# A change to a kernel

A Trainium2 kernel in raw Bass. Each change is traced through the code before it is run; then its result is given, and at the end why.

## The inputs

From the reference program:

~~~python
kernel_name = 'mk_xattn_ffn_d2_seqx_r4_43a457'
~~~

The reference program's inputs, by name, type and shape:

~~~text
x: float32 [16, 256, 256]
ctx_1024: float32 [16, 256, 256]
L0_xattn_igate_w: float32 [8, 768]
L0_xattn_igate_b: float32 [8]
L0_xattn_fgate_w: float32 [8, 768]
L0_xattn_fgate_b: float32 [8]
L0_xattn_ln_scale: float32 [256]
L0_ffn_gate_w: float32 [16, 256]
L0_ffn_Wg: float32 [16, 512, 256]
L0_ffn_Wu: float32 [16, 512, 256]
L0_ffn_Wd: float32 [16, 256, 512]
L0_ffn_Ws_g: float32 [512, 256]
L0_ffn_Ws_u: float32 [512, 256]
L0_ffn_Ws_d: float32 [256, 512]
L1_ffn_Wg: float32 [256, 8]
L1_ffn_bg: float32 [8]
L1_ffn_W1: float32 [8, 256, 1024]
L1_ffn_b1: float32 [8, 1024]
L1_ffn_W2: float32 [8, 1024, 256]
L1_ffn_b2: float32 [8, 256]
L1_ffn_gamma: float32 [256]
L1_ffn_beta: float32 [256]
~~~

## The kernel

This version passes the check below. Parts that the changes do not touch are left out, as marked.

~~~python
import numpy as np
import concourse.bass as bass
from concourse import mybir
from contextlib import ExitStack
FP = mybir.dt.float32
BF = mybir.dt.bfloat16
U32 = mybir.dt.uint32
I32 = mybir.dt.int32
FR = mybir.dt.float32r
ALU = mybir.AluOpType
ACT = mybir.ActivationFunctionType
AX = mybir.AxisListType
B, S, D, NH = 16, 256, 256, 8
N = B * S
E0, F0, CAP = 16, 512, 32
E1, H1 = 8, 1024
# ... lines 17 to 19 left out
EPS = 1e-5
# ... lines 21 to 23 left out
class Sig:
    def __init__(self, sem):
        self.sem, self.n, self.end, self.at = sem, 0, 0, {}
    def up(self, *key, by=1):
        self.n += by
        self.at[key] = self.n
        return self.sem, by
    def of(self, *key):
        if not self.end:
            return self.sem, 1
        return self.sem, self.at[key]
    def all(self):
        return self.sem, self.end or 1
# ... lines 37 to 50 left out
    def of(self, *use):
        return self.got.get(use, self.banks[0].t)
# ... lines 53 to 59 left out
def build(nc, A, out):
    ctx = ExitStack()
    with ctx:
        sigs = []
        def sig(name):
            s = Sig(ctx.enter_context(nc.semaphore(name)))
            sigs.append(s)
            return s
        def ring(name, n):
            return [sig(f"{name}{i}") for i in range(n)]
# ... lines 70 to 73 left out
        dACC = dram("dACC", [N, D])
# ... lines 75 to 87 left out
            def sb(self, name, shape, dt=FP):
                return self.st.enter_context(nc.sbuf_tensor(name, shape, dt))
            def ring(self, name, n, shape, dt=FP):
                return [self.sb(f"{name}{i}", shape, dt) for i in range(n)]
        def rows(b):
            return slice(256 * b, 256 * b + 256)
        def by_chunk(t):
            return t.rearrange("(c p) d -> p c d", p=128)
        def to_all(a, n):
            return a.rearrange("(a n) -> a n", a=1).to_broadcast([128, n])
        G = Mem()
        ctx.enter_context(G.st)
        ident = G.sb("ident", [128, 128])
        ones = G.sb("ones", [128, 256])
        hm4 = G.sb("hm4", [128, 4])
        tri = G.sb("tri", [128, 128])
        stri = G.sb("stri", [128, 128])
# ... lines 105 to 110 stand in the diff
        gw = M1.sb("gw", [128, 2, 4, 32])
        gb = M1.sb("gb", [128, 2])
        lns = M1.sb("lns", [128, D])
        rw = M1.sb("rw", [128, 2, E0])
# ... lines 115 to 280 left out
            def up(p, f, m):
                if p or f:
                    pe.wait_ge(*(a_ffn.of("gelu", *prev(p, f)) if m == 0 else v_ffn.of("gf", *prev(p, f))))
                if f == 0 and m == 0:
                    pe.wait_ge(*v_tail.of(2 * p + 1, "Hl"))
                    if p == 0:
                        pe.wait_ge(*v_w.of("ws", 2))
                n = 0
                for w, x in ((wsh, Hh), (wsh, Hl), (wsl, Hh)):
                    for k in range(2):
                        ins = pe.matmul(banks[4 + m].t[:, :], w[:, m, 512 * k + 128 * f:512 * k + 128 * f + 128],
                                        x[p % 2][:, k, :], start=n == 0, stop=n == 5)
                        n += 1
                ins.then_inc(*pe_ffn.up("up", p, f, m))
# ... lines 295 to 402 left out
        def dve_stage1(v):
# ... lines 404 to 422 left out
            def forget_1(g):
                v.wait_ge(*pe_prep.of("gate", g))
                if g == 0:
                    v.wait_ge(*small_ld.all())
                bank = misc.of("gate", g)
                v.tensor_scalar(r_z[:, :], bank[:, 256:512], gb[:, 1:2], None, ALU.add).then_inc(*v_prep.up("z0", g))
                v.tensor_scalar(r_ig[:, :], bank[:, 0:256], gb[:, 0:1], None, ALU.add).then_inc(*v_prep.up("rows", g))
# ... lines 430 to 527 left out
            def gate_up(p, f):
# ... lines 529 to 532 left out
                v.tensor_tensor(gf[:, :], gs[f % 2][:, :], banks[5].t[:, :], ALU.mult).then_inc(*v_ffn.up("gf", p, f))
            def add_down(p, tt):
                sum_down(v, p, tt)
            def route_max(r):
# ... lines 537 to 542 left out
                v.tensor_tensor(l3, l3, sm1[:, :].unsqueeze(2).to_broadcast([128, 16, E0]), ALU.subtract).then_inc(*v_rt.up("sub", r))
            def route_prob(r):
# ... lines 545 to 548 left out
                v.reciprocal(sm1[:, :], sm1[:, :]).then_inc(*v_rt.up("rec", r))
                v.wait_ge(*v_rt.of("rec", r))
                v.tensor_tensor(l3, l3, sm1[:, :].unsqueeze(2).to_broadcast([128, 16, E0]), ALU.mult).then_inc(*v_rt.up("prob", r))
# ... lines 552 to 583 left out
            def gate_weights():
                v.wait_ge(*gw_ld.all())
# ... lines 586 to 588 left out
            def other_weights():
                v.wait_ge(*rw_ld.all())
# ... lines 591 to 693 left out
        def act_stage1(a):
# ... lines 695 to 699 left out
            def forget_log(g):
# ... lines 701 to 703 left out
                a.activation(r_l[:, :], r_l[:, :], ACT.Ln, bias=ones[:, 0:1]).then_inc(*a_prep.up("ln", g))
            def forget_exp(g):
# ... lines 706 to 708 left out
                a.activation(r_wf[:, 128:256], r_nM[:, 128:256], ACT.Exp, bias=r_M[:, 127:128]).then_inc(*a_prep.up("wf", g))
            def cols_copy(g):
# ... lines 711 to 717 left out
                a.activation(cols[g % 2][:, 2:4, :], bank[:, 256:512].rearrange("p (i t) -> p i t", i=2), ACT.Identity,
                             scale=R32, bias=epsc[:, 0:1]).then_inc(*a_prep.up("cols", g, 0))
# ... lines 720 to 729 left out
            def decay(b, c):
# ... lines 731 to 738 left out
                for h in range(NH):
                    col = 32 * (b % 4) + h
                    ins = a.activation(Dm[b % 2][:, c, h, :], MB[b % 2][:, h, 128 * c:128 * c + 128], ACT.Exp,
                                       bias=cols[b // 4 % 2][:, c, col:col + 1])
# ... lines 743 to 778 left out
            for s in STEPS1:
# ... lines 780 to 819 left out
                else:
# ... lines 821 to 832 left out
                    if s == -3:
                        for m in range(3):
                            a.wait_ge(*ws_ld.all())
# ... lines 836 to 847 left out
                        q_copy(q)
        def pool_stage1(g):
            g.memset(ident[:, :], 0.0).then_inc(*const_g.up("id0"))
# ... lines 851 to 856 stand in the diff
                ins = g.memset(V[b][:, :, :, 32:33], 1.0)
            ins.then_inc(*const_g.up("V1"))
            g.wait_ge(*const_g.of("ones"))
# ... lines 860 to 870 left out
            def rsqrt(s, sig_, what, b):
                g.tensor_scalar(s[:, :, 9:10], s[:, :, 7:8], EPS, None, ALU.add).then_inc(*sig_.up(what + "+", b))
                g.wait_ge(*sig_.of(what + "+", b))
                g.tensor_tensor(s[:, :, 8:9], s[:, :, 9:10], mhalf[:, :].unsqueeze(1).to_broadcast([128, 2, 1]),
                                ALU.pow).then_inc(*sig_.up(what, b))
# ... lines 876 to 878 left out
            def weigh_v(b):
# ... lines 880 to 883 left out
                g.tensor_tensor(wV[b % 2][:, :, :], V[b % 2][:, 0, :, :],
                                cols[b // 4 % 2][:, 4, heads(b)].unsqueeze(2).to_broadcast([128, 8, 33]), ALU.mult).then_inc(*g_att.up("wV", b))
# ... lines 886 to 932 left out
        def sp_stage1(sp):
            def x_in(b):
                if b >= 4:
                    sp.wait_ge(*pe_prep.of("q", b - 4))
                sp.dma_start(xp[b % 4][:, :, :], by_chunk(A["x"][rows(b), :])).then_inc(*xp_ld[b % 4].up(b, by=16))
# ... lines 938 to 942 left out
            def ctx_in(b):
                if b >= 2:
                    sp.wait_ge(*pe_att.of("KV", b - 2))
                sp.dma_start(cb[b % 2][:, :, :], by_chunk(A["ctx"][rows(b), :])).then_inc(*cb_ld[b % 2].up(b, by=16))
            def residual_in(b):
                if b >= 2:
                    sp.wait_ge(*v_tail.of(b - 2, "x1"))
                sp.dma_start(xr[b % 2][:, :, :], by_chunk(A["x"][rows(b), :])).then_inc(*xr_ld[b % 2].up(b, by=16))
# ... lines 951 to 961 left out
            def h_out(b):
                sp.wait_ge(*v_tail.of(b, "Ht"))
                sp.dma_start(by_chunk(dH[rows(b), :]), Ht[b % 2][:, :, :]).then_inc(*H_st[b % 2].up(b, by=16))
# ... lines 965 to 978 left out
            def acc_out(p, tt):
                r0 = 512 * p + 128 * tt
                sp.wait_ge(*v_ffn.of("ys", p, tt))
                sp.dma_start(dACC[r0:r0 + 128, :], ys[tt][:, :]).then_inc(*acc_st[tt].up(p, by=16))
# ... lines 983 to 1017 left out
            for s in (*acc_st, *H_st):
                sp.wait_ge(*s.all())
# ... lines 1020 to 1039 left out
        w1_ld = sig("w1_loaded")
# ... lines 1041 to 1054 left out
            def up(x, f, m):
                bank = banks[2 * m + f % 2]
                was = bank.take(*((a_ex, "gelu", x, f) if m == 0 else (v_ex, "gf", x, f)))
                if was:
                    pe.wait_ge(*was)
                if f == 0:
                    pe.wait_ge(*v_ex.of("w", x, m))
                if f == 0 and m == 0:
                    pe.wait_ge(*v_ex.of("xl", x, 3))
                n = 0
                for a_, b_ in ((ewh, xeh), (ewl, xeh), (ewh, xel)):
                    for k in range(2):
                        ins = pe.matmul(bank.t[:, :], a_[m][x % 2][:, 512 * k + 128 * f:512 * k + 128 * f + 128],
                                        b_[x % 2][:, k, :], start=n == 0, stop=n == 5)
                        n += 1
                ins.then_inc(*pe_ex.up("up", x, f, m))
# ... lines 1071 to 1096 left out
        def dve_stage2(v):
# ... lines 1098 to 1106 left out
            def gate_up(x, f):
                v.wait_ge(*a_ex.of("gelu", x, f))
                v.wait_ge(*pe_ex.of("up", x, f, 1))
                v.tensor_tensor(egf[f % 2][:, :], eg[f % 2][:, :], banks[2 + f % 2].t[:, :], ALU.mult).then_inc(*v_ex.up("gf", x, f))
# ... lines 1111 to 1119 left out
            for x in range(E0):
# ... lines 1121 to 1130 left out
                if x == 3:
                    v.wait_ge(*sl_g.of("rows"))
                    v.tensor_scalar(sli[:, :], sli[:, :], TS - 1, None, ALU.bitwise_and).then_inc(*v_sl.up("in tile"))
                    v.wait_ge(*v_sl.of("in tile"))
                    v.tensor_scalar(slz[:, :, 1:2].bitcast(I32), sli[:, :].unsqueeze(2), N, None, ALU.add).then_inc(*v_sl.up("empty"))
# ... lines 1136 to 1182 left out
        def pool_stage2(g):
# ... lines 1184 to 1197 left out
            for s in H_st:
                g.wait_ge(*s.all())
            gather(0)
            gather(1)
            for x in range(E0 + 1):
                if x + 2 < E0:
                    gather(x + 2)
                if x == 1:
                    g.memset(slz[:, :, :], 0.0)
                    g.iota(sli[:, :], [[1, 8]], base=0, channel_multiplier=8).then_inc(*sl_g.up("rows"))
# ... lines 1208 to 1217 left out
        def sp_stage2(sp):
# ... lines 1219 to 1221 left out
            for x in range(E0):
# ... lines 1223 to 1225 left out
                if x == 5:
                    sp.wait_ge(*v_sl.of("empty"))
                    sp.dma_start(dSL.rearrange("(k p j) e -> p k (j e)", p=128, j=8),
                                 slz[:, :, :].rearrange("p j e -> p (j e)").unsqueeze(1).to_broadcast([128, SLROWS // 1024, 128])
                                 ).then_inc(*init_st.up("slots", by=16))
                if x % 2 == 0:
                    sp.dma_start(W1[:, x // 2, :, :], A["W1"][x // 2].rearrange("(k p) f -> p k f", p=128)).then_inc(*w1_ld.up(x, by=16))
# ... lines 1233 to 1235 left out
        FULL, PARTS = 2 * N // TS, E1 - 1
# ... lines 1237 to 1241 left out
                ORDER.append(FULL + t // 4 - 1)
        FIRST = ORDER.index(FULL)
        M6 = Mem()
# ... lines 1245 to 1252 stand in the diff
        rt3 = M4.ring("rt3", 2, [128, 4, 4, 8])
        c3T = M4.ring("c3T", 2, [128, 2, 512])
        mask3 = M4.sb("mask3", [128, 3, 128])
        w1r = M4.sb("w1r", [128, 2, E1])
        bgr = M4.sb("bgr", [128, E1])
        zer = M4.sb("zer", [128, 2, D])
        io8 = M4.sb("io8", [128, 8], I32)
        io8f = M4.sb("io8f", [128, 8])
        ti = M4.sb("ti", [128, FULL], I32)
        t256 = M4.sb("t256", [128, FULL])
        S3 = M4.ring("S3", 6, [128, 3, 128])
        sm3 = M4.ring("sm3", 2, [128, 2, 4, 16])
        en = M4.sb("en", [128, B // 2, 4, 2, 16])
        lg3 = M4.ring("lg3", 2, [128, 4, 8])
        v8 = M4.sb("v8", [128, 4, 8])
# ... lines 1268 to 1274 stand in the diff
        lo, hi, ov, key, own, val = (Q3[n // 4][:, n % 4, :].rearrange("p (t x) -> p t x", x=8) for n in range(6))
        code = M4.sb("code", [128, VISITS])
        codi = M4.sb("codi", [128, VISITS], I32)
        top = M4.sb("top", [128, FULL])
        picked = [zT[n][:, :, :].rearrange("p k (j t) -> p (k j) t", j=2) for n in range(2)]
        ln_ld, beta_st = sig("final_w_loaded"), sig("beta_added")
# ... lines 1281 to 1288 stand in the diff
        v_r3, c3_g = sig("dve_top2"), sig("pool_tables")
        sb3, qb3, tb3 = in_turn(banks[0:2]), in_turn(banks[2:4]), in_turn(banks[4:6])
        PAIRS = B // 2
        STEPS = range(PAIRS + 2)
        def at(j):
            return j if 0 <= j < PAIRS else None
        def chunks(b):
            return slice(2 * (b % 2), 2 * (b % 2) + 2)
        def pair_rows(j):
            return slice(512 * j, 512 * j + 512)
        def of_z(j):
            return sm3[j % 2][:, 0:2 if j >= 2 and at(j + 2) is not None else 1, :, :]
        def of_x(j):
            return sm3[j % 2][:, 1:2, :, :]
        def pe_stage3(pe):
            def own_scores(b):
                bank, was = sb3.take((b,), v_l1, "S", b)
# ... lines 1306 to 1315 left out
            def attend(b):
# ... lines 1317 to 1319 left out
                pe.wait_ge(*a_l1.of("Q", b))
                pe.wait_ge(*v_l1.of("S", b))
# ... lines 1322 to 1325 left out
            def z_transposed(b):
# ... lines 1327 to 1329 left out
                pe.wait_ge(*a_l1.of("z", b))
# ... lines 1331 to 1336 left out
            def logits(j):
# ... lines 1338 to 1340 left out
                if j == 0:
                    pe.wait_ge(*r3_ld.all())
                for c in range(4):
                    if c % 2 == 0:
                        pe.wait_ge(*a_l1.of("zT", 2 * j + c // 2))
# ... lines 1346 to 1378 left out
            pe.matmul(banks[6].t[:, 0:8], ones[:, 0:128], before[(PAIRS - 1) % 2][:, :, 4], start=True, stop=True).then_inc(*pe_l1.up("n"))
        def dve_stage3(v):
# ... lines 1381 to 1384 left out
            def mask_scores(b):
# ... lines 1386 to 1388 left out
                v.tensor_tensor(S3[b % 6][:, :, :], sb3.of(b)[:, 0:384].rearrange("p (m s) -> p m s", m=3),
                                mask3[:, :, :], ALU.mult).then_inc(*v_l1.up("S", b))
            def moments(s, t, to, j):
                for c in range(4):
                    ins = v.bn_stats(s[:, c, 0:6], t[:, c, :])
                ins.then_inc(*v_l1.up(to + "s", j))
                v.wait_ge(*v_l1.of(to + "s", j))
                for c in range(4):
                    ins = v.bn_aggr(s[:, c, 6:8], s[:, c, 0:6])
                ins.then_inc(*v_l1.up(to + "a", j))
            def x_eps(j):
                v.wait_ge(*v_l1.of("xa", j))
                s = of_x(j)
                v.tensor_scalar(s[:, :, :, 9:10], s[:, :, :, 7:8], EPS, None, ALU.add).then_inc(*v_l1.up("xv", j))
            def x_shift(j):
# ... lines 1404 to 1406 left out
                v.scalar_tensor_tensor(out=s[:, :, :, 10:11], in0=s[:, :, :, 6:7], scalar=-1.0, in1=s[:, :, :, 8:9],
                                       op0=ALU.mult, op1=ALU.mult).then_inc(*v_l1.up("xb", j))
            def z_eps(j):
                if j >= 2 and at(j + 2) is not None:
                    v.wait_ge(*v_l1.of("xa", j + 2))
                v.wait_ge(*v_l1.of("za", j))
                s = of_z(j)
                v.tensor_scalar(s[:, :, :, 9:10], s[:, :, :, 7:8], EPS, None, ALU.add).then_inc(*v_l1.up("zv", j))
            def z_shift(j):
# ... lines 1416 to 1418 left out
                    v.tensor_scalar(s[:, 1, :, 11:12], s[:, 1, :, 8:9], 1.0, None, ALU.add)
                v.scalar_tensor_tensor(out=s[:, :, :, 10:11], in0=s[:, :, :, 6:7], scalar=-1.0, in1=s[:, :, :, 8:9],
                                       op0=ALU.mult, op1=ALU.mult).then_inc(*v_l1.up("zb", j))
# ... lines 1422 to 1431 stand in the diff
            def z_stats(j):
# ... lines 1433 to 1439 stand in the diff
                                bgr[:, :].unsqueeze(1).to_broadcast([128, 4, 8]), ALU.add).then_inc(*v_l1.up("l", j))
            def fields(p):
                t = rt3[p % 2]
                return t[:, 0, :, :], t[:, 1:3, :, :], t[:, 3, :, :]
            def pick(p):
                i8f, oh, slot = fields(p)
                l = lg3[p % 2]
                v.wait_ge(*v_l1.of("l", p))
# ... lines 1448 to 1454 left out
                v.tensor_tensor(i8f[:, :, 2:3], v8[:, :, 1:2], v8[:, :, 0:1], ALU.subtract).then_inc(*v_r3.up(p, "gap"))
                v.wait_ge(*v_r3.of(p, "i8"))
                v.tensor_tensor(oh[:, :, :, :], i8[:, :, 0:2].rearrange("p c k -> p k c").unsqueeze(3).to_broadcast([128, 2, 4, 8]),
                                io8f[:, :].unsqueeze(1).unsqueeze(1).to_broadcast([128, 2, 4, 8]), ALU.is_equal).then_inc(*v_r3.up(p, "oh"))
# ... lines 1459 to 1462 left out
                v.tensor_tensor_scan(flat5(before[p % 2]), flat5(carry), flat5(firsts[p % 2]), 0.0, ALU.mult, ALU.add).then_inc(*v_r3.up(p, "before"))
            def flat5(t):
                return t[:, :, :].rearrange("p x c -> p (x c)")
            def slots(p):
# ... lines 1467 to 1469 left out
                v.wait_ge(*a_l1.of("he", p))
                v.tensor_scalar(i8f[:, :, 4:5], i8f[:, :, 3:4], 1.0, None, ALU.add).then_inc(*v_r3.up(p, "1+"))
                v.wait_ge(*pe_l1.of("r", p))
                v.scalar_tensor_tensor(out=slot, in0=io8f[:, :].unsqueeze(1).to_broadcast([128, 4, 8]), scalar=float(REG),
                                       in1=banks[7].t[:, 0:32].rearrange("p (x c) -> p c x", c=4),
                                       op0=ALU.mult, op1=ALU.add).then_inc(*v_r3.up(p, "place"))
                v.wait_ge(*v_r3.of(p, "1+"))
                v.reciprocal(en[:, p, :, 0, 0:1], i8f[:, :, 4:5]).then_inc(*v_r3.up(p, "w0"))
                v.wait_ge(*v_r3.of(p, "place"))
                v.tensor_tensor(oh[:, :, :, :], oh[:, :, :, :], slot.unsqueeze(1).to_broadcast([128, 2, 4, 8]),
                                ALU.mult).then_inc(*v_r3.up(p, "ohp"))
# ... lines 1481 to 1493 left out
            v.tensor_scalar(t256[:, :], ti[:, :], float(TS), None, ALU.mult).then_inc(*v_r3.up("tables"))
# ... lines 1495 to 1499 left out
            v.tensor_scalar(cn[:, 5, :], io8f[:, :], 65536.0 + REG, None, ALU.mult).then_inc(*v_r3.up("codes"))
            v.wait_ge(*v_r3.of("codes"))
            x_shift(1)
            for i in STEPS:
# ... lines 1504 to 1519 left out
                if at(i - 1) is not None:
                    if i == 1:
                        v.wait_ge(*r3_ld.all())
# ... lines 1523 to 1539 left out
            v.tensor_tensor_scan(cn[:, 1, :], ones[:, 0:8], cn[:, 2, :], 0.0, ALU.mult, ALU.add).then_inc(*v_r3.up("ends"))
# ... lines 1541 to 1550 left out
            v.scalar_tensor_tensor(out=key[:, :, :], in0=ov[:, :, :], scalar=8.0, in1=per_expert(4), op0=ALU.mult, op1=ALU.add).then_inc(*v_r3.up("key"))
# ... lines 1552 to 1559 left out
            v.tensor_tensor(hi[:, :, :], own[:, :, :], lo[:, :, :], ALU.mult).then_inc(*v_r3.up("own rows"))
            v.wait_ge(*v_r3.of("own rows"))
# ... lines 1562 to 1575 left out
            v.tensor_tensor_scan(lo[:, :, :].rearrange("p t x -> p (t x)"), ones[:, :], flat, 0.0, ALU.mult, ALU.add).then_inc(*v_r3.up("rank"))
            v.wait_ge(*v_r3.of("begin"))
            v.scalar_tensor_tensor(out=val[:, :, :], in0=val[:, :, :], scalar=-float(E1 * REG), in1=per_expert(5),
                                   op0=ALU.add, op1=ALU.add).then_inc(*v_r3.up("part row"))
            v.wait_ge(*v_r3.of("part row"))
            v.tensor_tensor(val[:, :, :], val[:, :, :], own[:, :, :], ALU.mult).then_inc(*v_r3.up("part rows"))
            v.wait_ge(*v_r3.of("part rows"))
            v.wait_ge(*v_r3.of("rank"))
            for j in range(PARTS):
                ins = v.scalar_tensor_tensor(out=picked[j // 4][:, j % 4, :], in0=lo[:, :, :].rearrange("p t x -> p (t x)"), scalar=float(j + 1),
                                             in1=val[:, :, :].rearrange("p t x -> p (t x)"), op0=ALU.is_equal, op1=ALU.mult)
# ... lines 1587 to 1591 left out
            v.tensor_scalar(code[:, FULL:VISITS], code[:, FULL:VISITS], float(E1 * REG), None, ALU.add).then_inc(*v_r3.up("part code"))
            decode(slice(FULL, VISITS), "part")
        def act_stage3(a):
            a.dma_start(w1r[:, :, :], A["L1g"].rearrange("(k p) e -> p k e", p=128)).then_inc(*r3_ld.up("w", by=16))
            a.dma_start(bgr[:, :], to_all(A["bg"], E1)).then_inc(*r3_ld.up("b", by=16))
            def normed(dst, kind, key, b):
# ... lines 1598 to 1604 stand in the diff
                j, t0 = b // 2, 256 * (b % 2)
                a.wait_ge(*pe_l1.of("T", b))
                if j >= 2 and b % 2 == 0:
                    a.wait_ge(*pe_l1.of("l", j - 2))
# ... lines 1609 to 1615 stand in the diff
                ins.then_inc(*a_l1.up("x+", b))
            def gap_exp(p):
                t = rt3[p % 2][:, 0, :, :]
                a.wait_ge(*v_r3.of(p, "gap"))
                a.activation(t[:, :, 3:4], t[:, :, 2:3], ACT.Exp).then_inc(*a_l1.up("he", p))
# ... lines 1621 to 1624 left out
            def z_normed(b):
                j = b // 2
                if j >= 3:
                    a.wait_ge(*z_st[j % 3].of(j - 3))
# ... lines 1629 to 1634 left out
            for i in STEPS:
# ... lines 1636 to 1649 left out
                if i == 2:
                    a.wait_ge(*c3_g.of("zer"))
                    for d_ in (dOUT, dZ):
                        a.dma_start(by_chunk(d_[N:N + TS, :]), zer[:, :, :]).then_inc(*pad_st.up("zer", by=16))
        def pool_stage3(g):
# ... lines 1655 to 1661 left out
            def rsqrt(s, what, j):
                g.wait_ge(*v_l1.of(what + "v", j))
                t = s.rearrange("p n c e -> p (n c) e")
                g.tensor_tensor(t[:, :, 8:9], t[:, :, 9:10], mhalf[:, :].unsqueeze(1).to_broadcast([128, t.shape[1], 1]),
                                ALU.pow).then_inc(*g_l1.up(what, j))
            def slots_out(p, c):
                if p == 0 and c == 0:
                    g.wait_ge(*init_st.all())
# ... lines 1670 to 1677 left out
            for i in range(PAIRS + 2):
# ... lines 1679 to 1687 left out
                    slots_out(i - 2, 3)
        def sp_stage3(sp):
            def ctxT_in(j):
                if j >= 2:
# ... lines 1692 to 1701 stand in the diff
            ctxT_in(1)
            for s in sc_st:
                sp.wait_ge(*s.all())
            x_in(0)
            x_in(1)
            ctxT_in(2)
            x_in(2)
            ctxT_in(3)
            x_in(3)
# ... lines 1711 to 1718 stand in the diff
                    for d_ in (dZ, dOUT):
# ... lines 1720 to 1726 stand in the diff
        w2r = M7.ring("w2r", 3, [128, 2048])
        xs = M7.ring("xs", 3, [128, 2, D])
        es = M7.ring("es", 6, [128, 2, 2])
        b1c = M7.ring("b1c", 6, [128, 8])
# ... lines 1731 to 1744 left out
        sy_st = sig("tile_y_added")
        pe_t, v_t, a_t = sig("pe_tile"), sig("dve_tile"), sig("act_tile")
        ab4 = in_turn(banks[1:4])
        UNITS = []
# ... lines 1749 to 1772 left out
            def up(i, half):
                n = UNIT[i, 1, half]
                vh, vl = (t[n % 3][:, :].rearrange("p (k f) -> p k f", k=2) for t in (wh, wl))
                for q_ in range(2):
                    bank, was = ab4.take((i, half, q_), a_t, "gelu", i, half, q_)
                    if was:
                        pe.wait_ge(*was)
                    if q_ == 0:
                        pe.wait_ge(*v_t.of("w", n))
                        if half == 0:
                            pe.wait_ge(*v_t.of("xl", i))
                    for c in range(2):
                        fs = slice(128 * (2 * q_ + c), 128 * (2 * q_ + c) + 128)
                        m = 0
                        for ww, xx in ((vh, xh), (vh, xl), (vl, xh)):
                            for k in range(2):
                                ins = pe.matmul(bank[:, TS * c:TS * c + width(i)], ww[:, k, fs], xx[i % 2][:, k, 0:width(i)], start=m == 0, stop=m == 5)
                                m += 1
                    ins.then_inc(*pe_t.up("up", i, half, q_))
# ... lines 1792 to 1818 left out
        def freed(n):
            i, kind, half = UNITS[n]
# ... lines 1821 to 1827 left out
        def dve_stage4(v):
# ... lines 1829 to 1834 left out
            def w_low(n):
                i, kind, half = UNITS[n]
# ... lines 1837 to 1839 left out
                if (kind, half) == (2, 1):
                    v.wait_ge(*w2_ld[i % 3].of(i))
                    v.tensor_copy(w_dst(wh[n % 3], kind), src).then_inc(*v_t.up("wh", n))
# ... lines 1843 to 1845 left out
                v.tensor_tensor(w_dst(wl[n % 3], kind), src, w_dst(wh[n % 3], kind), ALU.subtract).then_inc(*v_t.up("w", n))
# ... lines 1847 to 1854 left out
            for n, (i, kind, half) in enumerate(UNITS):
# ... lines 1856 to 1865 left out
                elif half == 1:
# ... lines 1867 to 1874 left out
                    v.tensor_scalar(y1[i % 2][:, tt, :], y1[i % 2][:, tt, :], es[i % 6][:, tt, 0:1], None, ALU.mult).then_inc(*v_t.up("yw", i))
        def act_stage4(a):
            regs = {}
            def expert(i):
                if i not in regs:
                    if i == FIRST:
                        a.wait_ge(*v_r3.of("part tiles"))
                    regs[i] = a.value_load(te[0:1, 0, ORDER[i]:ORDER[i] + 1], min_val=0, max_val=E1 - 1)
                    regs.pop(i - 2, None)
                return regs[i]
            def w_high(n):
                i, kind, half = UNITS[n]
                if (kind, half) != (2, 1):
                    if n >= 3:
                        a.wait_ge(*pe_t.of(*freed(n - 3)))
                    if kind == 2:
                        a.wait_ge(*w2_ld[i % 3].of(i))
                    src = w1_src(expert(i), half) if kind == 1 else w2_src(i, half)
                    a.copy(w_dst(wh[n % 3], kind), src).then_inc(*a_t.up("w", n))
            def x_high(i):
                a.wait_ge(*pe_t.of("x", i))
# ... lines 1896 to 1902 stand in the diff
            w_high(1)
            x_high(0)
            for n, (i, kind, half) in enumerate(UNITS):
                if n + 2 < len(UNITS):
                    w_high(n + 2)
                if kind == 1:
                    for q_ in range(2):
# ... lines 1910 to 1917 left out
                        for c in range(2):
                            cc = 4 * half + 2 * q_ + c
                            ins = a.activation(g_[:, c, 0:width(i)], ab4.of(i, half, q_)[:, TS * c:TS * c + width(i)], ACT.Gelu, bias=b1c[i % 6][:, cc:cc + 1])
# ... lines 1921 to 1927 left out
                elif half == 1 and width(i) == TS:
                    a.wait_ge(*v_t.of("y", i, 0))
                    a.activation(y1[i % 2][:, 0, :], y1[i % 2][:, 0, :], ACT.Copy, scale=es[i % 6][:, 0, 0:1]).then_inc(*a_t.up("yw", i))
        def pool_stage4(g):
# ... lines 1932 to 1939 left out
            g.wait_ge(*pad_st.all())
            for i in range(3):
                gather(i)
            for i in range(VISITS):
                if i + 3 < VISITS:
# ... lines 1945 to 1953 stand in the diff
                        g.wait_ge(*sy_st.of(i - 1))
# ... lines 1955 to 1961 stand in the diff
                    sp.wait_ge(*sy_st.of(i - 6))
                if i == FIRST:
                    sp.wait_ge(*v_r3.of("part tiles"))
                r = sp.value_load(te[0:1, 1, ORDER[i]:ORDER[i] + 1], min_val=0, max_val=E1 * REG)
                sp.dma_start(es[i % 6][:, 0:len(blocks(i)), :], dSL[bass.ds(r, width(i)), 0:2].rearrange("(c p) d -> p c d", p=128)).then_inc(*es_ld[i % 6].up(i, by=16))
            def biases(i):
                r = sp.value_load(te[0:1, 0, ORDER[i]:ORDER[i] + 1], min_val=0, max_val=E1 - 1)
# ... lines 1969 to 1973 left out
                sp.dma_start(b2c[i % 4][:, :], A["b2"][bass.ds(r, 1), :].to_broadcast([128, D])).then_inc(*b2_ld[i % 4].up(i, by=16))
            def second_w(i):
                r = sp.value_load(te[0:1, 0, ORDER[i]:ORDER[i] + 1], min_val=0, max_val=E1 - 1)
# ... lines 1977 to 1979 left out
            sp.wait_ge(*sx_st.all())
            sp.wait_ge(*v_r3.of("full tiles"))
            for i in range(VISITS + 3):
# ... lines 1983 to 1988 left out
                if i == 5:
                    sp.dma_start(gam[:, :], to_all(A["gamma"], D)).then_inc(*ln_ld.up("g", by=16))
                    sp.dma_start(bet[:, :], to_all(A["beta"], D)).then_inc(*ln_ld.up("b", by=16))
        M7.st.close()
        M8 = Mem()
# ... lines 1994 to 2005 stand in the diff
                v.wait_ge(*a_f.of("sum", j))
# ... lines 2007 to 2016 stand in the diff
                    ins = v.bn_stats(s[:, c, 0:6], zc[j][:, c, :])
                ins.then_inc(*v_f.up("s", j))
                v.wait_ge(*v_f.of("s", j))
# ... lines 2020 to 2051 stand in the diff
            def sums(j):
                for c in range(4):
                    if c % 2 == 0:
                        a.wait_ge(*fz_ld[2 * j + c // 2].of())
                    ins = a.activation(banks[c].t[:, 0:256], zc[j][:, c, :], ACT.Identity, accum_out=fsm[j][:, c, 12:13])
                ins.then_inc(*a_f.up("sum", j))
            def squares(j):
                a.wait_ge(*v_f.of("m", j))
# ... lines 2060 to 2102 stand in the diff
        M3.st.close()
        def tensor_program(pe):
            for stage in (pe_stage1, pe_stage2, pe_stage3, pe_stage4):
                stage(pe)
# ... lines 2107 to 2164 left out
~~~

## The check

Each version is built for the chip and then run in the instruction-level simulator with its race detector on. The run must end, and the outputs must be finite and agree with the reference within bounds. A version can fail by a data race, a semaphore race, a deadlock, NaN or inf, wrong values, a read of memory that it has not written, or a refusal by the build. The simulator fills memory that was never written with NaN and refuses most reads of bytes that still belong to an earlier tile. The race detector takes semaphore waits and drains, with what follows from them, as order. Queue order serves between TensorE's matmuls and transposes, except in the row-tile case below; on another engine it does not order a compute instruction's write after an earlier compute instruction's read, whatever the distance. It also counts as data races, when nothing orders them, two engines on one PSUM bank and 32-partition quadrant, reads included; two matmuls from different row tiles of one tiling mode into one bank and quadrant; and two Pool instructions in which different Q7 cores both read or both write the same 16 partitions, the cores being counted from each operand's start partition. A wait on an engine's compute instruction covers its earlier compute instructions. Most reads of SBUF or PSUM bytes last written under another tensor's name are refused, padding included.

## Change 1, to the kernel above

~~~diff
--- before.py
+++ after.py
@@ -105,6 +105,7 @@
         idxJ = G.sb("idxJ", [128, 4, E0], U32)
         wJ = G.sb("wJ", [128, 4, E0])
         mhalf = G.sb("mhalf", [128, 1])
+        epsb = G.sb("epsb", [128, 1])
         const_g = sig("const_pool")
         M1 = Mem()
         gw0 = M1.sb("gw0", [128, 2, 6, 8])
@@ -851,6 +852,7 @@
             g.memset(gb[:, :], 0.0)
             g.memset(gw[:, :, :, :], 0.0).then_inc(*const_g.up("gb0"))
             g.memset(ones[:, :], 1.0)
+            g.memset(epsb[:, :], EPS)
             g.memset(mhalf[:, :], -0.5).then_inc(*const_g.up("ones"))
             g.iota(pint[:, 0:1], [[0, 1]], base=0, channel_multiplier=1).then_inc(*const_g.up("pint"))
             for b in range(2):
@@ -1245,8 +1247,9 @@
         te = M6.sb("te", [128, 2, VISITS], I32)
         gam = M6.sb("gam", [128, D])
         bet = M6.sb("bet", [128, D])
+        x2 = M6.ring("x2", B // 2, [128, 4, D])
         M4 = Mem()
-        M4.sb("gap", [128, E1, 8, D])
+        M4.sb("gap", [128, 8, 4, D])
         firsts = M4.ring("firsts", 2, [128, 8, 5])
         before = M4.ring("before", 2, [128, 8, 5])
         carry = M4.sb("carry", [128, 8, 5])
@@ -1268,7 +1271,6 @@
         i8 = M4.sb("i8", [128, 4, 8], U32)
         po = M4.sb("po", [128, B // 2, 4, 2], U32)
         cn = M4.sb("cn", [128, 6, 8])
-        x2 = M4.ring("x2", 4, [128, 4, D])
         z3 = M4.ring("z3", 3, [128, 4, D])
         Q3 = M4.ring("Q3", 2, [128, 4, D])
         zT = M4.ring("zT", 2, [128, 2, 512])
@@ -1281,8 +1283,7 @@
         r3_ld, init_st, pad_st = sig("top2_w_loaded"), sig("slots_cleared"), sig("pads_cleared")
         sl_g, v_sl = sig("pool_empty_slots"), sig("dve_empty_slots")
         ct_ld = ring("ctxT_loaded", 2)
-        x2_ld = ring("x2_loaded", 4)
-        x3_st = ring("x3_stored", 4)
+        x2_ld = ring("x2_loaded", B // 2)
         z_st = ring("z_stored", 3)
         sx_st = sig("slots_written")
         pe_l1, v_l1, a_l1, g_l1 = sig("pe_linear"), sig("dve_linear"), sig("act_linear"), sig("pool_linear")
@@ -1422,10 +1423,10 @@
             def x_stats(j):
                 if j >= 2:
                     v.wait_ge(*a_l1.of("x+", 2 * j - 3))
-                v.wait_ge(*x2_ld[j % 4].of(j))
-                moments(sm3[j % 2][:, 1, :, :], x2[j % 4], "x", j)
+                v.wait_ge(*x2_ld[j].of(j))
+                moments(sm3[j % 2][:, 1, :, :], x2[j], "x", j)
             def add_attention(b):
-                x = x2[b // 2 % 4][:, chunks(b), :]
+                x = x2[b // 2][:, chunks(b), :]
                 v.wait_ge(*pe_l1.of("Q", b))
                 v.wait_ge(*a_l1.of("x+", b))
                 v.tensor_tensor(x, x, qb3.of(b)[:, :].rearrange("p (c d) -> p c d", c=2), ALU.add).then_inc(*v_l1.up("x3", b))
@@ -1433,7 +1434,7 @@
                 if j >= 2:
                     v.wait_ge(*a_l1.of("z", 2 * j - 3))
                 v.wait_ge(*v_l1.of("x3", 2 * j + 1))
-                moments(sm3[j % 2][:, 0, :, :], x2[j % 4], "z", j)
+                moments(sm3[j % 2][:, 0, :, :], x2[j], "z", j)
             def add_bias(j):
                 v.wait_ge(*pe_l1.of("l", j))
                 v.tensor_tensor(lg3[j % 2][:, :, :], banks[6].t[:, 0:32].rearrange("p (c x) -> p c x", c=4),
@@ -1598,7 +1599,7 @@
                 j = b // 2
                 a.wait_ge(*v_l1.of(*(("zb", j) if kind == 0 else ("xb", j) if j < 4 else ("zb", j - 2))))
                 for c in range(2 * (b % 2), 2 * (b % 2) + 2):
-                    ins = a.activation(dst[:, c, :], x2[j % 4][:, c, :], ACT.Identity, scale=sm3[j % 2][:, kind, c, 8:9],
+                    ins = a.activation(dst[:, c, :], x2[j][:, c, :], ACT.Identity, scale=sm3[j % 2][:, kind, c, 8:9],
                                        bias=sm3[j % 2][:, kind, c, 10:11])
                 ins.then_inc(*a_l1.up(key, b))
             def z_copy(b):
@@ -1609,7 +1610,7 @@
                 a.copy(zT[j % 2][:, :, t0:t0 + 256], tb3.of(b)[:, :].rearrange("p (k t) -> p k t", k=2)).then_inc(*a_l1.up("zT", b))
             def add_q(b):
                 j = b // 2
-                x, s = x2[j % 4], sm3[j % 2][:, 1, :, :]
+                x, s = x2[j], sm3[j % 2][:, 1, :, :]
                 a.wait_ge(*a_l1.of("Q", b))
                 for c in range(2 * (b % 2), 2 * (b % 2) + 2):
                     ins = a.activation(x[:, c, :], x[:, c, :], ACT.Identity, scale=s[:, c, 11:12], bias=s[:, c, 10:11])
@@ -1692,10 +1693,7 @@
                     sp.wait_ge(*pe_l1.of("S", 2 * j - 3))
                 sp.dma_start(c3T[j % 2][:, :, :], A["ctxT"][:, pair_rows(j)].rearrange("(k p) t -> p k t", p=128)).then_inc(*ct_ld[j % 2].up(j, by=16))
             def x_in(j):
-                if j >= 4:
-                    sp.wait_ge(*x3_st[j % 4].of(j - 4))
-                    sp.wait_ge(*a_l1.of("z", 2 * j - 7))
-                sp.dma_start(x2[j % 4][:, :, :], by_chunk(dACC[pair_rows(j), :])).then_inc(*x2_ld[j % 4].up(j, by=16))
+                sp.dma_start(x2[j][:, :, :], by_chunk(dACC[pair_rows(j), :])).then_inc(*x2_ld[j].up(j, by=16))
             sp.wait_ge(*pe_ex.of("x", E0 - 1, 3))
             sp.wait_ge(*pe_ex.of("up", E0 - 2, 3, 1))
             ctxT_in(0)
@@ -1711,8 +1709,6 @@
             ctxT_in(4)
             for i in STEPS:
                 if at(i) is not None:
-                    sp.wait_ge(*v_l1.of("x3", 2 * i + 1))
-                    sp.dma_start(by_chunk(out[pair_rows(i), :]), x2[i % 4][:, :, :]).then_inc(*x3_st[i % 4].up(i, by=16))
                     if i and at(i + 4) is not None:
                         ctxT_in(i + 4)
                     sp.wait_ge(*a_l1.of("z", 2 * i + 1))
@@ -1720,7 +1716,7 @@
                         sp.dma_start(by_chunk(d_[pair_rows(i), :]), z3[i % 3][:, :, :]).then_inc(*z_st[i % 3].up(i, by=16))
                 if at(i + 4) is not None:
                     x_in(i + 4)
-            for s in (*x3_st, *z_st):
+            for s in z_st:
                 sp.wait_ge(*s.all())
         M4.st.close()
         M7 = Mem()
@@ -1896,7 +1892,7 @@
                 if i >= 2:
                     a.wait_ge(*pe_t.of("up", i - 2, 1, 1))
                 a.copy(xh[i % 2][:, :, 0:width(i)], banks[0].t[:, :].rearrange("p (k t) -> p k t", k=2)[:, :, 0:width(i)]).then_inc(*a_t.up("xh", i))
-            for s in (w1_ld, pad_st, *x3_st, *z_st):
+            for s in (w1_ld, pad_st, *z_st):
                 a.wait_ge(*s.all())
             a.wait_ge(*v_r3.of("full tiles"))
             w_high(0)
@@ -1945,9 +1941,10 @@
                     gather(i + 3)
                 if i == 4:
                     g.wait_ge(*ln_ld.all())
-                if 0 <= i - 4 < B:
-                    g.dma_start(by_chunk(out[rows(i - 4), :]), bet[:, :].unsqueeze(1).to_broadcast([128, 2, D]), accum_op=ALU.add
-                                ).then_inc(*beta_st.up(i - 4, by=16))
+                    g.wait_ge(*a_l1.of("z", B - 1))
+                if 0 <= i - 4 < PAIRS:
+                    g.tensor_tensor(x2[i - 4][:, :, :], x2[i - 4][:, :, :], bet[:, :].unsqueeze(1).to_broadcast([128, 4, D]),
+                                    ALU.add).then_inc(*beta_st.up(i - 4))
                 for tt in reversed(blocks(i)):
                     g.wait_ge(*(v_t if tt == blocks(i)[-1] else a_t).of("yw", i))
                     if i and tt == blocks(i)[-1]:
@@ -1955,7 +1952,6 @@
                     g.indirect_dma_start(out=dOUT[:, :], out_offset=bass.IndirectOffsetOnAxis(ap=es[i % 6][:, tt, 1:2].bitcast(U32), axis=0),
                                          in_=y1[i % 2][:, tt, :], in_offset=None, compute_op=ALU.add).then_inc(*sy_st.up(i, by=16))
             g.wait_ge(*sy_st.all())
-            g.wait_ge(*beta_st.all())
         def sp_stage4(sp):
             def entries(i):
                 if i >= 6:
@@ -1994,12 +1990,13 @@
         fsm = M8.ring("fsm", PAIRS, [128, 4, 16])
         zc = M8.ring("zc", PAIRS, [128, 4, D])
         nc_ = M8.ring("nc", 4, [128, 4, D])
-        xc = M8.ring("xc", 3, [128, 4, D])
-        ADDED = 2 * (PAIRS - 3)
         BY_ACT = (3, 6)
-        fz_ld, fx_ld = ring("moe_loaded", B), ring("x3_loaded", 3)
-        out_ad, out_st = ring("out_added", 8), sig("out_stored")
+        fz_ld = ring("moe_loaded", B)
+        out_st = ring("out_stored", 8)
         v_f, a_f, g_f = sig("dve_final"), sig("act_final"), sig("pool_final")
+        def free_nc(eng, b):
+            if b >= 8:
+                eng.wait_ge(*out_st[b % 8].of(b - 8))
         def dve_stage5(v):
             def negative_mean(j):
                 s = fsm[j]
@@ -2007,10 +2004,6 @@
                 v.tensor_scalar(s[:, :, 11:12], s[:, :, 12:13], -1.0 / D, None, ALU.mult).then_inc(*v_f.up("m", j))
             def stats(j):
                 s = fsm[j]
-                if j in BY_ACT:
-                    v.wait_ge(*a_f.of("squares", j))
-                    v.tensor_scalar(s[:, :, 9:10], s[:, :, 13:14], 1.0 / D, EPS, ALU.mult, ALU.add).then_inc(*v_f.up("v", j))
-                    return
                 for c in range(4):
                     if c % 2 == 0:
                         v.wait_ge(*fz_ld[2 * j + c // 2].of())
@@ -2020,32 +2013,46 @@
                 for c in range(4):
                     ins = v.bn_aggr(s[:, c, 6:8], s[:, c, 0:6])
                 ins.then_inc(*v_f.up("a", j))
-                v.wait_ge(*v_f.of("a", j))
-                v.tensor_scalar(s[:, :, 9:10], s[:, :, 7:8], EPS, None, ALU.add).then_inc(*v_f.up("v", j))
             def shift(j):
                 s = fsm[j]
-                v.wait_ge(*g_f.of("r", j))
-                mean, sign = (s[:, :, 11:12], 1.0) if j in BY_ACT else (s[:, :, 6:7], -1.0)
-                v.scalar_tensor_tensor(out=s[:, :, 10:11], in0=mean, scalar=sign, in1=s[:, :, 8:9],
-                                       op0=ALU.mult, op1=ALU.mult).then_inc(*v_f.up("b", j))
-            def scale(b):
+                v.wait_ge(*a_f.of("d", j))
+                v.reciprocal(s[:, :, 8:9], s[:, :, 9:10]).then_inc(*v_f.up("r", j))
+                if j not in BY_ACT:
+                    v.wait_ge(*v_f.of("r", j))
+                    v.scalar_tensor_tensor(out=s[:, :, 10:11], in0=s[:, :, 6:7], scalar=-1.0, in1=s[:, :, 8:9],
+                                           op0=ALU.mult, op1=ALU.mult).then_inc(*v_f.up("b", j))
+            def weigh(b):
                 n = nc_[b // 2 % 4][:, chunks(b), :]
                 v.wait_ge(*a_f.of("n", b))
                 v.tensor_tensor(n, n, gam[:, :].unsqueeze(1).to_broadcast([128, 2, D]), ALU.mult).then_inc(*v_f.up("g", b))
-                if b >= ADDED:
-                    v.wait_ge(*v_f.of("g", b))
-                    v.wait_ge(*fx_ld[(b - ADDED) // 2].all())
-                    v.tensor_tensor(n, n, xc[(b - ADDED) // 2][:, chunks(b), :], ALU.add).then_inc(*v_f.up("y", b))
+            def whole(j):
+                s, n = fsm[j], nc_[j % 4]
+                free_nc(v, 2 * j)
+                free_nc(v, 2 * j + 1)
+                for c in range(4):
+                    ins = v.scalar_tensor_tensor(out=n[:, c, :], in0=zc[j][:, c, :], scalar=s[:, c, 11:12], in1=gam[:, :],
+                                                 op0=ALU.add, op1=ALU.mult)
+                ins.then_inc(*v_f.up("centred", j))
+                v.wait_ge(*v_f.of("centred", j))
+                v.wait_ge(*v_f.of("r", j))
+                v.wait_ge(*beta_st.all())
+                for c in range(4):
+                    ins = v.scalar_tensor_tensor(out=n[:, c, :], in0=n[:, c, :], scalar=s[:, c, 8:9], in1=x2[j][:, c, :],
+                                                 op0=ALU.mult, op1=ALU.add)
+                    if c % 2:
+                        ins.then_inc(*v_f.up("y", 2 * j + c // 2))
             for j in range(PAIRS + 1):
-                if j < PAIRS:
+                if j < PAIRS and j not in BY_ACT:
                     stats(j)
                 if j == 1:
                     v.wait_ge(*ln_ld.all())
-                if j:
-                    scale(2 * j - 2)
-                    scale(2 * j - 1)
+                if j and j - 1 not in BY_ACT:
+                    weigh(2 * j - 2)
+                    weigh(2 * j - 1)
                 if j < PAIRS:
                     shift(j)
+                if j in BY_ACT:
+                    whole(j)
                 if j + 2 in BY_ACT:
                     negative_mean(j + 2)
         def act_stage5(a):
@@ -2060,43 +2067,47 @@
                 for c in range(4):
                     ins = a.activation(banks[c].t[:, 0:256], zc[j][:, c, :], ACT.Square, bias=fsm[j][:, c, 11:12], accum_out=fsm[j][:, c, 13:14])
                 ins.then_inc(*a_f.up("squares", j))
+            def deviation(j):
+                s = fsm[j]
+                if j in BY_ACT:
+                    a.wait_ge(*a_f.of("squares", j))
+                    a.activation(s[:, :, 9:10], s[:, :, 13:14], ACT.Sqrt, scale=1.0 / D, bias=epsb[:, 0:1]).then_inc(*a_f.up("d", j))
+                else:
+                    a.wait_ge(*v_f.of("a", j))
+                    a.activation(s[:, :, 9:10], s[:, :, 7:8], ACT.Sqrt, bias=epsb[:, 0:1]).then_inc(*a_f.up("d", j))
+            deviation(0)
             for j in range(PAIRS):
                 s = fsm[j]
-                a.wait_ge(*v_f.of("b", j))
-                for c in range(4):
-                    b = 2 * j + c // 2
-                    if c % 2 == 0 and j >= 4:
-                        a.wait_ge(*out_ad[b % 8].of(b - 8))
-                    ins = a.activation(nc_[j % 4][:, c, :], zc[j][:, c, :], ACT.Identity, scale=s[:, c, 8:9], bias=s[:, c, 10:11])
-                    if c % 2:
-                        ins.then_inc(*a_f.up("n", b))
+                if j not in BY_ACT:
+                    a.wait_ge(*v_f.of("b", j))
+                    for c in range(4):
+                        b = 2 * j + c // 2
+                        if c % 2 == 0:
+                            free_nc(a, b)
+                        ins = a.activation(nc_[j % 4][:, c, :], zc[j][:, c, :], ACT.Identity, scale=s[:, c, 8:9], bias=s[:, c, 10:11])
+                        if c % 2:
+                            ins.then_inc(*a_f.up("n", b))
+                if j + 1 < PAIRS and j + 1 not in BY_ACT:
+                    deviation(j + 1)
                 if j + 3 in BY_ACT:
                     sums(j + 3)
                 if j + 2 in BY_ACT:
                     squares(j + 2)
+                    deviation(j + 2)
         def pool_stage5(g):
-            def add(b):
-                g.wait_ge(*v_f.of("g", b))
-                g.dma_start(by_chunk(out[rows(b), :]), nc_[b // 2 % 4][:, chunks(b), :], accum_op=ALU.add
-                            ).then_inc(*out_ad[b % 8].up(b, by=16))
-            for j in range(PAIRS):
-                s = fsm[j]
-                g.wait_ge(*v_f.of("v", j))
-                g.tensor_tensor(s[:, :, 8:9], s[:, :, 9:10], mhalf[:, :].unsqueeze(1).to_broadcast([128, 4, 1]), ALU.pow).then_inc(*g_f.up("r", j))
-                if 0 < j <= ADDED // 2:
-                    add(2 * j - 2)
-                    add(2 * j - 1)
+            for b in range(B):
+                if b // 2 not in BY_ACT:
+                    n = nc_[b // 2 % 4][:, chunks(b), :]
+                    g.wait_ge(*v_f.of("g", b))
+                    g.tensor_tensor(n, n, x2[b // 2][:, chunks(b), :], ALU.add).then_inc(*g_f.up("y", b))
         def sp_stage5(sp):
             sp.wait_ge(*sy_st.all())
             for b in range(B):
                 sp.dma_start(zc[b // 2][:, chunks(b), :], by_chunk(dOUT[rows(b), :])).then_inc(*fz_ld[b].up(by=16))
-            sp.wait_ge(*beta_st.all())
-            for b in range(ADDED, B):
-                sp.dma_start(xc[(b - ADDED) // 2][:, chunks(b), :], by_chunk(out[rows(b), :])).then_inc(*fx_ld[(b - ADDED) // 2].up(b, by=16))
-            for b in range(ADDED, B):
-                sp.wait_ge(*v_f.of("y", b))
-                sp.dma_start(by_chunk(out[rows(b), :]), nc_[b // 2 % 4][:, chunks(b), :]).then_inc(*out_st.up(b, by=16))
-            for s in (*out_ad, out_st):
+            for b in range(B):
+                sp.wait_ge(*(v_f if b // 2 in BY_ACT else g_f).of("y", b))
+                sp.dma_start(by_chunk(out[rows(b), :]), nc_[b // 2 % 4][:, chunks(b), :]).then_inc(*out_st[b % 8].up(b, by=16))
+            for s in out_st:
                 sp.wait_ge(*s.all())
         M8.st.close()
         M6.st.close()
~~~

### Trace

1. The hunks in order:
   - `epsb` [128,1] is added to G with a Pool memset before `const_g` "ones".
   - `x2` becomes eight buffers at the end of M6. `gap` in M4 is halved and the four-buffer `x2` leaves M4.
   - `x2_ld` has eight semaphores, `x3_st` is gone, and indices change from `j % 4` to `j`.
   - `x_in` loses its two waits. The store of x3 to `out` and the `x3_st` waits go.
   - In stage 4, the accumulate DMA of `bet` becomes eight Pool adds into `x2`, with one wait on `a_l1` "z". The closing `beta_st` wait goes.
   - Stage 5 loses `xc`, `fx_ld` and `out_ad`. It gains `out_st` times eight, `free_nc`, `whole`, `deviation` (Sqrt), a DVE reciprocal and Pool adds.

2. `epsb`: its memset comes before the memset that carries "ones", so a wait on that count covers it. ACT already reads `ones[:, 0:1]` as a bias in `forget_log`, which needs the same count. The bytes live in G, which stays open. No unwritten read follows.

3. Layout. `x2` is 8 × 4096 = 32768 bytes per partition. The old gap was 8·8·256·4 = 65536 and the new one is 8·4·256·4 = 32768. So `firsts` through `cn`, with `c3T` and `S3` among them, keep their addresses but for the few bytes that `epsb` adds in G, and tiles after `x2`'s old place move down about 16384. M4's top falls by about 16384, so stage 3 needs less space.

4. Does an early `x2` load hit stage 2 data? The first `x_in` stands after `for s in sc_st: sp.wait_ge(*s.all())`, the last scatters of stage 2. `c3T` loads ahead of that wait, at an address unchanged but for the few bytes of `epsb`. `z3`, `Q3` and `zT`, which moved, receive results that depend on `x2_ld`. Closed for the visible writers.

5. M7 now starts about 32768 bytes later, and only 32768 bytes of gap lie over it before M4's live tiles. `w2r` is 24576, `xs` 6144, `es` 96 and `b1c` 192, in total 31008, so those four fit inside the gap. Later M7 tiles (lines 1731 to 1744) cover `c3T`, `mask3`, `S3` and perhaps `cn`. Stage 4's SP and ACT wait for "full tiles", yet DVE afterwards still computes "part" values from `cn`, `Q3` and `zT`. PE and DVE are finished with `c3T` and `S3` by then. Which M7 tile reaches `cn`, some 62000 bytes up, is left out. The printed lines show no overlap with an early writer, but the risk stays open.

6. `x2` in stage 3. `x_in(4)` comes at i = 0 and writes `x2[4]`, a fresh buffer, so the removed waits on the old use of slot 0 are not needed. `x_stats(4)` waits `x2_ld[4].of(4)` = 16. `x_in(7)` comes at i = 3. The key `j` matches `.up(j, by=16)`. Closed.

7. Pool adds: i = 4 to 11 handle pairs 0 to 7. At i = 4 Pool waits `ln_ld` and `a_l1.of("z", B - 1)`. That "z" follows "zb", the statistics and "x3", so DVE's writes and reads of `x2` and ACT's reads are behind it. VISITS = 32 + 7 = 39, so all eight happen, and `beta_st` ends at 8. The operands are SBUF fp32, legal for Pool. The sum x3 + beta is formed once.

8. Removed `g.wait_ge(*beta_st.all())`: does Pool's own read of `x2[0]` in stage 5 follow its write? For b = 0 Pool waits `v_f` "g" 0, behind ACT "n", behind `fz_ld`, behind SP's `sy_st.all()`. The last of those indirect DMAs were issued by Pool after the adds. Both instructions use partitions 0 to 127, so each Q7 core reads only what it wrote. The Trainium skill says a core starts instruction N+1 once its share of N is finished, and warns about partitions another core wrote. Here no other core is involved. The race detector's view is slightly less certain, since the DMA must carry Pool's earlier work. For b ≥ 8, SP's stores, `out_st` and `whole`'s `beta_st.all()` also stand in the chain.

9. Stage 5, first trips.
   - ACT `deviation(0)` waits "a" 0 from `stats(0)`. DVE `shift(0)` waits "d" 0, then makes "r" and "b". ACT writes n 0 and 1, does `deviation(1)`, then `sums(3)`.
   - DVE j = 1: `stats(1)`, `weigh(0)`, `weigh(1)`, `shift(1)`, `negative_mean(3)`.
   - ACT j = 1: n 2 and 3, `deviation(2)` after `stats(2)`, `squares(3)`, `deviation(3)`.
   - No cycle.

10. Middle. DVE j = 3: `weigh(4)`, `weigh(5)`, `shift(3)`, `whole(3)`. The mean at column 11 is ordered through "m" → squares → "d". `zc[3]` is ordered through ACT's `fz_ld` waits. Between its two passes `whole` waits "centred", "r" and `beta_st` = 8. ACT j = 3: `deviation(4)` after `stats(4)`, then `sums(6)`. DVE j = 4 then gets `negative_mean(6)`.

11. Reuse of `nc_`: for b = 8, ACT waits `out_st[0].of(0)` = 16, before overwriting pair 0. `whole(6)` waits stores 4 and 5; pair 7 waits 6 and 7, which depend on `whole(3)`, already done. SP stores in order, b = 0 to 15, taking `v_f` "y" for pairs 3 and 6 and `g_f` "y" otherwise. Each `out_st` holds two DMAs, the second issued only after the first was waited for by the buffer's writer. DVE's last trip runs weigh 14 and 15. Closed.

12. Values: Sqrt(var + EPS), or Sqrt(sum/D + EPS) for pairs 3 and 6, then the reciprocal, replaces pow −0.5. In `whole`, (z − mean)·gamma·r + (x3 + beta) equals the other path's result. The Trainium skill measures Sqrt within 58 ULP on [1,2), small beside ordinary bounds. The input is positive, so no NaN.

13. Relative to each other M7 and M8 keep their places, and M8 shrinks by `xc`. The total for M7 cannot be formed, but no printed size comes near the limit.

14. The riskiest access is Pool's stage 5 read of `x2` after its own add. It is closed by the same-core mapping and the chain through `sy_st.all()`. The M7 overlap of step 5 is the second concern, and its deciding lines are left out. The forecast is a pass, with a data race the likeliest alternative.

Verdict before the run: it passes the check (chance of passing: 69 in 100).

### Result

The version failed with a data race.

~~~text
RaceCondition: Single-core race (core 0)
READ(x20) without proper synchronization with prior op WRITE(x20) which is Pool instruction #432, but this READ is only synchronized with Pool instructions through #387.
Prior Instruction I-19329 :  PL TensorTensor wait:S[act_linear]>=69 out=[dt.float32@x20_set:[[1024, 128], [1, 1024]]] in=[dt.float32@x20_set:[[1024, 128], [1, 1024]], dt.float32@bet_set:[[256, 128], [0, 4], [1, 256]]] op=AluOpType.add  update:S[beta_added]++1
Current Instruction I-19853 :  PL TensorTensor wait:S[dve_final]>=7 out=[dt.float32@nc0_set:[[1024, 128], [1, 512]]] in=[dt.float32@nc0_set:[[1024, 128], [1, 512]], dt.float32@x20_set:[[1024, 128], [1, 512]]] op=AluOpType.add  update:S[pool_final]++1
~~~

## Trying a fix

Pool's stage 5 add reads `x20`, that is `x2[0]`, for b = 0. Prior instruction #432 is Pool's own stage 4 add of `bet`, which increments `beta_added` (`beta_st`). The current instruction waits only for `dve_final` >= 7, and that wait carries Pool's work through #387. Queue order does not order the read after the write, and the chain through `sy_st.all()` shows the completion of DMAs, not of the adds issued before them, so step 8 closed this wrongly. The change set it off by removing `g.wait_ge(*beta_st.all())` from the end of `pool_stage4`. The repair puts a wait for all eight adds before Pool's first read. One wait at that place covers every later b; DVE's `whole` already has its own.

~~~diff
--- before.py
+++ after.py
@@ -1953,4 +1953,5 @@
                                          in_=y1[i % 2][:, tt, :], in_offset=None, compute_op=ALU.add).then_inc(*sy_st.up(i, by=16))
             g.wait_ge(*sy_st.all())
+            g.wait_ge(*beta_st.all())
         def sp_stage4(sp):
             def entries(i):
~~~

The adds of i = 4 to 11 count `beta_st` to 8, and the restored wait stands after all of them on Pool, so it can be met and every stage 5 read of `x2` on Pool follows its write. No bytes and no increments are added. The remaining risk is a fault the first one hid, in the reuse of `nc_`, in `whole` or in the Sqrt values; recounting the printed waits shows none, so a pass is likely. Chance of passing: 88 in 100.

The patched version passed the check.

The run confirms that one wait for all eight adds removes the reported race and that no second fault was behind it. It does not show how a chip behaves, since the patched version was not run on one. The patch cures the fault for the check with a real order. It gives up one small part of the change, the removal of that closing wait.

## Why change 1 failed

The deciding rule is that the completion of a DMA which Pool queued after a compute instruction is not the completion of that instruction. It comes from the check, which credits waits and drains, and from the message.

Before the change `bet` went into `out` by accumulate DMAs. Pool's closing wait on `beta_st` ordered its stage 5 accumulates into `out` behind them.

A chip is likely unharmed: both operands start at partition 0, so each Q7 core reads what it wrote itself. The Trainium skill's GPSIMD page warns of partitions written by a different core.

On a chip. Only the checker objects to this; by the code and the pages no harm to the result on a chip follows (not run).

The trace in hindsight. Step 8 went wrong. It asked the right question of the removed `g.wait_ge(*beta_st.all())`, then rested on the same-core map and the chain through `sy_st.all()`. It noted the doubt itself, that "the DMA must carry Pool's earlier work", but did not settle it, and step 14 called the access closed.

The check's line "A wait on an engine's compute instruction covers its earlier compute instructions" concerns an engine's instruction, while `.then_inc(*sy_st.up(i, by=16))` sits on a DMA. The same-core map bears on the chip and creates no order for the checker.

DVE first waits on `beta_st` in `whole(3)`, which comes after the weighs of `b` = 0 to 5. So Pool's reads for those `b` had no cover, and step 8's further chain served only `b` >= 8. The patched version passed with the wait restored, and no race from the layout of steps 3 and 5 appeared.

To carry over. When a wait on a Pool compute instruction is removed, check that each later read of the result, Pool's own included, still follows a drain or a wait for that instruction or for a later Pool compute instruction. The wait may be the reader's own or may reach it through another engine, as `whole(3)` does here for `b` >= 8. The completion of a DMA that Pool issued afterwards does not count for it, unless Pool had waited for that instruction or drained before it issued the DMA.
